# A change to a kernel

A Trainium2 kernel in raw Bass. Each change is traced through the code before it is run; then its result is given, and at the end why.

## The inputs

From the reference program:

~~~python
kernel_name = 'mk_cond_resid_d4_seqx_r2_c711b4'
~~~

The reference program's inputs, by name, type and shape:

~~~text
x: float32 [2, 2048, 512]
itok_B_0_63: int32 [2]
itok_B_0_7: int32 [2]
itok_B_0_8: int32 [2]
itok_B_0_3: int32 [2]
L0_cond_W: float32 [64, 512, 512]
L0_cond_b: float32 [64, 512]
L1_cond_wi: float32 [2048, 512]
L1_cond_wo: float32 [512, 2048]
L1_cond_common_wi_a: float32 [16, 512]
L1_cond_common_wi_b: float32 [2048, 16]
L1_cond_common_wo_a: float32 [16, 2048]
L1_cond_common_wo_b: float32 [512, 16]
L1_cond_experts_wi_a: float32 [8, 16, 512]
L1_cond_experts_wi_b: float32 [8, 2048, 16]
L1_cond_experts_wo_a: float32 [8, 16, 2048]
L1_cond_experts_wo_b: float32 [8, 512, 16]
L2_cond_W1: float32 [10, 512, 128]
L2_cond_b1: float32 [10, 128]
L2_cond_W2: float32 [10, 128, 512]
L2_cond_b2: float32 [10, 512]
L2_cond_gamma: float32 [10, 512]
L2_cond_beta: float32 [10, 512]
L3_cond_lora_A: float32 [4, 16, 512]
L3_cond_lora_B: float32 [4, 512, 16]
L3_cond_lang_embed: float32 [4, 512]
~~~

## The kernel

This version passes the check below. Parts that the changes do not touch are left out, as marked.

~~~python
from contextlib import ExitStack
import concourse.bass as bass
from concourse import mybir
F32 = mybir.dt.float32
F16 = mybir.dt.float16
I32 = mybir.dt.int32
ALU = mybir.AluOpType
ACT = mybir.ActivationFunctionType
P = 128
D = 512
F = 2048
NB = 2
T = 512
GROUPS = 8
PER_SEQ = GROUPS // NB
DC = D // P
FC = F // P
RANK = 16
R2 = 2 * RANK
R6 = 3 * R2
W0_SCALE = 64.0
HIDDEN_SCALE = 16.0
WO_SCALE = 64.0
# ... lines 24 to 33 left out
STAGE_SLOTS = 6
HIDDEN_SLOTS = 3
SUM_SLOTS = 2
B2_AT, GAMMA_AT, BETA_AT, B1_AT, VEC2 = 0, DC, 2 * DC, 3 * DC, 3 * DC + 1
def staging_plan():
    plan = {(0, -1): [("W0", 0, k) for k in range(DC)]
            + [("WiA", 0, 0), ("WiB", 0, 0), ("WoB", 0, 0), ("WoA", 0, 0)]
            + [("w", 0, u) for u in range(4)]}
    later = [("W1", 0, 0), ("W2", 0, 0), ("B3", 0, 0)] + [("W0", 1, k) for k in range(DC)]
# ... lines 43 to 56 stand in the diff
        plan[PER_SEQ, k] = [("w", 1, 2 * k + 4), ("w", 1, 2 * k + 5)]
    return plan
def build(nc, x, ids, w0, b0, wi, wo, wi_a, wi_b, wo_a, wo_b, w1, w2, vec2, a3, b3, emb, out):
    plan = staging_plan()
    order = [item for place in plan.values() for item in place]
    at = {item: n for n, item in enumerate(order)}
    plain = [item for item in order if item[0] != "w"]
    plain_at = {item: n for n, item in enumerate(plain)}
    ctx = ExitStack()
    with ctx:
        def sb(name, shape, dt=F32):
            return ctx.enter_context(nc.sbuf_tensor(name, shape, dt))
        def sem(name):
            return ctx.enter_context(nc.semaphore(name))
        wi_h, wi_l = (sb(f"wi_{p}", [P, FC, DC, P], F16) for p in "hl")
        wo_h, wo_l = (sb(f"wo_{p}", [P, FC, D], F16) for p in "hl")
        w0_h, w0_l = (sb(f"w0_{p}", [P, NB, DC, D], F16) for p in "hl")
        w1_h, w1_l = (sb(f"w1_{p}", [P, NB, DC, P], F16) for p in "hl")
        w2_h, w2_l = (sb(f"w2_{p}", [P, NB, D], F16) for p in "hl")
# ... lines 76 to 79 left out
        a3_s = sb("a3_s", [P, NB, DC, R2], F16)
        b3_s = sb("b3_s", [R6, NB, D], F16)
        stage = sb("stage", [P, STAGE_SLOTS, D])
        wsum = sb("wsum", [P, SUM_SLOTS, D])
        x_in = sb("x_in", [P, DC, T])
        x_h, x_l = (sb(f"x_{p}", [P, DC, T], F16) for p in "hl")
        x1 = sb("x1", [P, DC, T])
        x1_h, x1_l = (sb(f"x1_{p}", [P, DC, T], F16) for p in "hl")
        hid_h, hid_l = (sb(f"hid_{p}", [P, HIDDEN_SLOTS, T], F16) for p in "hl")
        x2 = sb("x2", [P, DC, T])
        x23_h, x23_l = (sb(f"x23_{p}", [P, DC, T], F16) for p in "hl")
        y = sb("y", [P, DC, T])
        o = sb("o", [P, DC, T])
        up_h, up_l = (sb(f"up_{p}", [P, T], F16) for p in "hl")
        total = sb("total", [P, T])
        up = total
        total_h, total_l = (sb(f"total_{p}", [P, T], F16) for p in "hl")
        rstd = sb("rstd", [P, T])
        low_s = sb("low_s", [R6, T], F16)
        b0_s = sb("b0_s", [P, NB, DC])
        vec2_s = sb("vec2_s", [P, NB, VEC2])
        emb_s = sb("emb_s", [P, NB, DC])
# ... lines 102 to 104 left out
        ones = sb("ones", [P, P], F16)
        eps = sb("eps", [P, 1])
        acc = [ctx.enter_context(nc.psum_tensor(f"acc{m}", [P, T], F32)) for m in range(DC)]
        hid = [ctx.enter_context(nc.psum_tensor(f"hid{m}", [P, T], F32)) for m in range(2)]
# ... lines 109 to 115 stand in the diff
        l0_done = sem("l0_done")
        hid_done = sem("hid_done")
# ... lines 118 to 124 stand in the diff
        x_high = sem("x_high")
        x1_full = sem("x1_full")
        hid_high = sem("hid_high")
# ... lines 128 to 134 stand in the diff
        x3_high = sem("x3_high")
        low_high = sem("low_high")
        out_biased = sem("out_biased")
# ... lines 138 to 141 left out
        tile_done = sem("tile_done")
        a3_low = sem("a3_low")
        x_low = sem("x_low")
        x1_high = sem("x1_high")
        x1_low = sem("x1_low")
        hid_low = sem("hid_low")
        x2_full = sem("x2_full")
# ... lines 149 to 156 stand in the diff
        x3_full = sem("x3_full")
        x3_low = sem("x3_low")
        low_low = sem("low_low")
        out_ready = sem("out_ready")
# ... lines 161 to 163 left out
        def plain_tile(item):
# ... lines 165 to 174 left out
            dst, scale, first = {
                "WiA": (wi_a_s[:, b, :], WI_A_SCALE, 2 * R2), "WiB": (wi_b_s[:, b, t], WI_B_SCALE, R2),
                "WoA": (wo_a_s[:, b, t], WO_A_SCALE, 2 * R2), "WoB": (wo_b_s[:, b, :], WO_B_SCALE, R2),
                "B3": (b3_s[:, b, :], B3_SCALE, 2 * R2)}[name]
            return scale, src[0:R6], dst, dst, slice(first, first + R2)
# ... lines 180 to 186 stand in the diff
                [sp.value_load(ids_s[0:1, NB * n + b:NB * n + b + 1], min_val=0, max_val=most[n] - 1)
                 for b in range(NB)] for n in range(4))
            def load_stage(item):
# ... lines 190 to 202 left out
                else:
                    rows = R6
                    src = {"WiA": lambda: wi_a[expert[b]], "WiB": lambda: wi_b[expert[b], :, t],
                           "WoA": lambda: wo_a[expert[b], :, t], "WoB": lambda: wo_b[expert[b]],
                           "B3": lambda: b3[lora[b]]}[name]()
                if n >= STAGE_SLOTS:
                    sp.wait_ge(tile_done, n - STAGE_SLOTS + 1)
                sp.dma_start(stage[0:rows, slot, :], src).then_inc(stage_in[slot], 16)
# ... lines 211 to 222 stand in the diff
                sp.dma_start(emb_s[:, b, :], emb[lora[b]]).then_inc(small_in, 16)
                sp.dma_start(a3_in[:, b, :, :], a3[lora[b]]).then_inc(small_in, 16)
            for item in plan[0, -1][DC:]:
                load_stage(item)
            load_x(1)
            for k in range(FC):
                for item in plan[0, k]:
# ... lines 230 to 247 stand in the diff
            pool.memset(ones[:, :], 1.0 / D).then_inc(const_set, 1)
            pool.memset(eps[:, :], LN_EPS).then_inc(const_set, 1)
            pool.wait_ge(const_set, 1)
# ... lines 251 to 262 left out
        def _(pe):
            def three(dst, weights, data, first=True, last=True):
                (wh, wl), (xh, xl) = weights, data
                pe.matmul(dst, wh, xh, start=first, stop=False)
                pe.matmul(dst, wh, xl, start=False, stop=False)
                return pe.matmul(dst, wl, xh, start=False, stop=last)
            def merge_lora(b, u):
                k = u // 2
                if (b, u) != (0, 0):
                    last_unit = ("w", b, u - 1) if u else ("w", b - 1, 2 * FC - 1)
                    pe.wait_ge(tile_done, at[last_unit] + 1)
                part = k * P // D
                for item in ([("WiA", b, 0), ("WiB", b, part)] if u % 2 == 0 else [("WoA", b, part), ("WoB", b, 0)]):
                    pe.wait_ge(tile_done, at[item] + 1)
                f = slice(k * P, (k + 1) * P)
                if u % 2 == 0:
                    for c in range(DC):
                        d = slice(c * P, (c + 1) * P)
                        last = pe.matmul(merge[:, d], wi_a_s[:, b, d], wi_b_s[:, b, f], start=True, stop=True)
# ... lines 282 to 294 stand in the diff
                for c in range(DC):
# ... lines 296 to 340 stand in the diff
                elif k >= 2:
                    pe.wait_ge(hid_low, FC * s + k - 1)
                if prep:
                    pe.wait_ge(merged_low, 2 * FC * b + 2 * k + 1)
                for c in range(DC):
                    last = three(hid[k % 2][:, :], (wi_h[:, k, c, :], wi_l[:, k, c, :]),
                                 (x1_h[:, c, :], x1_l[:, c, :]), c == 0, c == DC - 1)
                last.then_inc(hid_done, 1)
            def second_product(s, b, k, prep, tail):
                pe.wait_ge(hid_low, FC * s + k + 1)
                if k == 0 and tail:
                    pe.wait_ge(x2_full, DC * s)
                if prep:
                    pe.wait_ge(merged_low, 2 * FC * b + 2 * k + 2)
                slot = k % HIDDEN_SLOTS
                for m in range(DC):
                    d = slice(m * P, (m + 1) * P)
                    last = three(acc[m][:, :], (wo_h[:, k, d], wo_l[:, k, d]),
# ... lines 359 to 370 stand in the diff
                    if prep and k < FC - 2:
# ... lines 372 to 393 stand in the diff
                step(s, 0, False, True, 0)
            step(PER_SEQ, 1, True, True, 0)
# ... lines 396 to 409 stand in the diff
                n = at[item]
                if item[0] == "W0":
                    act.wait_ge(eye_added, DC * item[1] + item[2] + 1)
                else:
                    act.wait_ge(stage_in[n % STAGE_SLOTS], 16 * (n // STAGE_SLOTS + 1))
                scale, src, high, _, _ = plain_tile(item)
                act.activation(high, src, ACT.Copy, scale=scale).then_inc(plain_high, 1)
            def high_a3(b):
                act.wait_ge(small_in, 16 * 4 * NB)
                act.activation(a3_s[:, b, :, 0:RANK], a3_in[:, b, :, :], ACT.Copy, scale=A3_SCALE)\
                    .then_inc(a3_high, 1)
            def high_merged(b, u):
                n = 2 * FC * b + u
                act.wait_ge(tile_done, at["w", b, u] + 1)
# ... lines 424 to 534 stand in the diff
            step(PER_SEQ, 1, True, True, 0, True)
            with act.Fori(PER_SEQ + 1, GROUPS - 1) as s:
# ... lines 537 to 555 stand in the diff
                _, b, c = item
                n = at[item]
                dve.wait_ge(stage_in[n % STAGE_SLOTS], 16 * (n // STAGE_SLOTS + 1))
                part = stage[:, n % STAGE_SLOTS, c * P:(c + 1) * P]
                dve.tensor_tensor(part, part, ident[:, :], ALU.add).then_inc(eye_added, 1)
            def low_plain(item):
                dve.wait_ge(plain_high, plain_at[item] + 1)
                scale, src, high, low, rows = plain_tile(item)
                dve.scalar_tensor_tensor(low[rows], src[rows], scale, high[rows], ALU.mult, ALU.subtract)\
                    .then_inc(tile_done, 1)
            def low_a3(b):
                dve.wait_ge(a3_high, b + 1)
                dve.scalar_tensor_tensor(a3_s[:, b, :, RANK:R2], a3_in[:, b, :, :], A3_SCALE, a3_s[:, b, :, 0:RANK],
                                         ALU.mult, ALU.subtract).then_inc(a3_low, 1)
            def sum_unit(b, u):
                n = 2 * FC * b + u
                slot = at["w", b, u]
                dve.wait_ge(stage_in[slot % STAGE_SLOTS], 16 * (slot // STAGE_SLOTS + 1))
                dve.wait_ge(merge_done, n + 1)
                if n >= SUM_SLOTS:
                    dve.wait_ge(merged_low, n - SUM_SLOTS + 1)
                dve.scalar_tensor_tensor(wsum[:, n % SUM_SLOTS, :], stage[:, slot % STAGE_SLOTS, :],
                                         HIDDEN_SCALE if u % 2 == 0 else WO_SCALE, merge[:, :],
                                         ALU.mult, ALU.add).then_inc(tile_done, 1)
            def split_x(s):
# ... lines 581 to 593 stand in the diff
                dve.wait_ge(x1_high, DC * s + m + 1)
                dve.tensor_tensor(x1_l[:, m, :], x1[:, m, :], x1_h[:, m, :], ALU.subtract).then_inc(x1_low, 1)
            def low_hidden(s, k):
# ... lines 597 to 706 stand in the diff
                step(s, 0, False, True, True)
            step(PER_SEQ, 1, True, True, True)
            with dve.Fori(PER_SEQ + 1, GROUPS - 1) as s:
# ... lines 710 to 733 stand in the diff
           L2_cond_W1, L2_cond_b1, L2_cond_W2, L2_cond_b2, L2_cond_gamma, L2_cond_beta,
           L3_cond_lora_A, L3_cond_lora_B, L3_cond_lang_embed):
# ... lines 736 to 741 left out
        both = [np.concatenate([common, e], axis=0) for e in experts]
# ... lines 743 to 776 left out
~~~

## The check

Each version is built for the chip and then run in the instruction-level simulator with its race detector on. The run must end, and the outputs must be finite and agree with the reference within bounds. A version can fail by a data race, a semaphore race, a deadlock, NaN or inf, wrong values, a read of memory that it has not written, or a refusal by the build. The simulator fills memory that was never written with NaN and refuses most reads of bytes that still belong to an earlier tile. The race detector takes semaphore waits and drains, with what follows from them, as order. Queue order serves between TensorE's matmuls and transposes, except in the row-tile case below; on another engine it does not order a compute instruction's write after an earlier compute instruction's read, whatever the distance. It also counts as data races, when nothing orders them, two engines on one PSUM bank and 32-partition quadrant, reads included; two matmuls from different row tiles of one tiling mode into one bank and quadrant; and two Pool instructions in which different Q7 cores both read or both write the same 16 partitions, the cores being counted from each operand's start partition. A wait on an engine's compute instruction covers its earlier compute instructions. Most reads of SBUF or PSUM bytes last written under another tensor's name are refused, padding included.

## Change 1, to the kernel above

~~~diff
--- before.py
+++ after.py
@@ -43,14 +43,12 @@
     later += [("WiA", 1, 0), ("WoB", 1, 0)] + [(n, 1, j) for j in range(4) for n in ("WiB", "WoA")]
     later += [("W1", 1, 0), ("W2", 1, 0), ("B3", 1, 0)]
     for k in range(FC):
-        plan[0, k] = []
+        plan[0, k] = [("w", 0, 2 * k + 4), ("w", 0, 2 * k + 5)] if k < FC - 2 else []
         if k in (1, 5, 9):
             plan[0, k] += [("WiB", 0, k // 4 + 1), ("WoA", 0, k // 4 + 1)]
         elif k > 1:
             plan[0, k] += later[:2]
             later = later[2:]
-        if k < FC - 2:
-            plan[0, k] += [("w", 0, 2 * k + 4), ("w", 0, 2 * k + 5)]
     assert not later
     plan[PER_SEQ, -1] = [("w", 1, u) for u in range(4)]
     for k in range(FC - 2):
@@ -109,7 +107,10 @@
         side = ctx.enter_context(nc.psum_tensor("side", [P, T], F32))
         merge = ctx.enter_context(nc.psum_tensor("merge", [P, T], F32))
         l0_bank = [hid[0], hid[1], side, hid[0]]
+        whole = (slice(0, T), side, [side] * DC, side, side, side)
+        halves = [(slice(h * T // 2, (h + 1) * T // 2), hid[0], acc, hid[1], side, merge) for h in range(2)]
         small_in = sem("small_in")
+        x0_in = [sem(f"x0_in{c}") for c in range(DC)]
         x_loaded = sem("x_loaded")
         stage_in = [sem(f"stage_in{n}") for n in range(STAGE_SLOTS)]
         stored = sem("stored")
@@ -118,7 +119,7 @@
         chunk_done = sem("chunk_done")
         up_done = sem("up_done")
         down_done = sem("down_done")
-        stat_done = sem("stat_done")
+        stat_done = [sem(f"stat_done{n}") for n in range(2)]
         low_done = sem("low_done")
         lora_done = sem("lora_done")
         merge_done = sem("merge_done")
@@ -128,7 +129,7 @@
         x2_high = sem("x2_high")
         up_full = sem("up_full")
         adapted = sem("adapted")
-        total_high = sem("total_high")
+        total_high = [sem(f"total_high{n}") for n in range(2)]
         squared = sem("squared")
         std_done = sem("std_done")
         scaled = sem("scaled")
@@ -149,8 +150,8 @@
         x2_low = sem("x2_low")
         up_low = sem("up_low")
         y_full = sem("y_full")
-        summed = sem("summed")
-        total_low = sem("total_low")
+        summed = [sem(f"summed{n}") for n in range(2)]
+        total_low = [sem(f"total_low{n}") for n in range(2)]
         centred = sem("centred")
         rstd_done = sem("rstd_done")
         normed = sem("normed")
@@ -180,7 +181,8 @@
         @block.sync
         def _(sp):
             sp.dma_start(ids_s[:, :], ids[:, :]).then_inc(stored, 16)
-            sp.dma_start(x_in[:, :, :], x[0]).then_inc(x_loaded, 16)
+            for c in range(2):
+                sp.dma_start(x_in[:, c, :], x[0, :, c, :]).then_inc(x0_in[c], 16)
             sp.wait_ge(stored, 16)
             most = (w0.shape[0], wi_a.shape[0], w1.shape[0], a3.shape[0])
             cat, expert, language, lora = (
@@ -211,12 +213,15 @@
             def load_x(s):
                 sp.wait_ge(x_low, DC * s)
                 sp.dma_start(x_in[:, :, :], x[s]).then_inc(x_loaded, 16)
-            def store(t):
+            def store(t, group, at):
                 for m in range(DC):
                     sp.wait_ge(out_ready, DC * t + m + 1)
-                    sp.dma_start(out[t, :, m, :], o[:, m, :]).then_inc(stored, 16)
+                    sp.dma_start(out[group, :, m, at[0]], o[:, m, at[0]]).then_inc(stored, 16)
             for item in plan[0, -1][:DC]:
                 load_stage(item)
+                if item[2] < 2:
+                    c = item[2] + 2
+                    sp.dma_start(x_in[:, c, :], x[0, :, c, :]).then_inc(x0_in[c], 16)
             for b in range(NB):
                 sp.dma_start(b0_s[:, b, :], b0[cat[b]]).then_inc(small_in, 16)
                 sp.dma_start(vec2_s[:, b, :], vec2[language[b]]).then_inc(small_in, 16)
@@ -230,18 +235,19 @@
                     load_stage(item)
             with sp.Fori(1, PER_SEQ) as s:
                 load_x(s + 1)
-                store(s - 1)
+                store(s - 1, s - 1, whole)
             for k in range(-1, FC - 2):
                 for item in plan[PER_SEQ, k]:
                     load_stage(item)
             load_x(PER_SEQ + 1)
-            store(PER_SEQ - 1)
+            store(PER_SEQ - 1, PER_SEQ - 1, whole)
             with sp.Fori(PER_SEQ + 1, GROUPS - 1) as s:
                 load_x(s + 1)
-                store(s - 1)
-            store(GROUPS - 2)
-            store(GROUPS - 1)
-            sp.wait_ge(stored, 16 + 16 * DC * GROUPS)
+                store(s - 1, s - 1, whole)
+            store(GROUPS - 2, GROUPS - 2, whole)
+            for h in range(2):
+                store(GROUPS - 1 + h, GROUPS - 1, halves[h])
+            sp.wait_ge(stored, 16 + 16 * DC * (GROUPS + 1))
         @block.gpsimd
         def _(pool):
             pool.memset(ident[:, :], 0.0).then_inc(const_set, 1)
@@ -282,13 +288,12 @@
                 else:
                     last = pe.matmul(merge[:, :], wo_a_s[:, b, f], wo_b_s[:, b, :], start=True, stop=True)
                 last.then_inc(merge_done, 1)
-            def layer0(s, b, m, tail):
+            def layer0(s, b, m):
                 if m == 0:
                     pe.wait_ge(x_high, DC * s + DC)
                     pe.wait_ge(x_low, DC * s + DC)
                     pe.wait_ge(tile_done, at["W0", b, DC - 1] + 1)
-                    if tail:
-                        pe.wait_ge(hid_low, FC * s)
+                    pe.wait_ge(hid_low, FC * s)
                 if m == 3:
                     pe.wait_ge(x1_full, DC * s + 1)
                 d = slice(m * P, (m + 1) * P)
@@ -296,45 +301,63 @@
                     last = three(l0_bank[m][:, :], (w0_h[:, b, c, d], w0_l[:, b, c, d]),
                                  (x_h[:, c, :], x_l[:, c, :]), c == 0, c == DC - 1)
                 last.then_inc(l0_done, 1)
-            def adapter_up(t, b, drained):
+            def first_layer0(b):
+                for c in range(DC):
+                    pe.wait_ge(x_high, c + 1)
+                    pe.wait_ge(x_low, c + 1)
+                    pe.wait_ge(tile_done, at["W0", b, c] + 1)
+                    for m in range(DC):
+                        d = slice(m * P, (m + 1) * P)
+                        last = three(acc[m][:, :], (w0_h[:, b, c, d], w0_l[:, b, c, d]),
+                                     (x_h[:, c, :], x_l[:, c, :]), c == 0, c == DC - 1)
+                        if c == DC - 1:
+                            last.then_inc(l0_done, 1)
+            def adapter_up(t, b, where):
                 pe.wait_ge(x2_high, DC * t + DC)
                 pe.wait_ge(x2_low, DC * t + DC)
                 pe.wait_ge(tile_done, at["W1", b, 0] + 1)
-                pe.wait_ge(*drained)
+                cols, bank = where[:2]
                 for c in range(DC):
-                    last = three(side[:, :], (w1_h[:, b, c, :], w1_l[:, b, c, :]),
-                                 (x23_h[:, c, :], x23_l[:, c, :]), c == 0, c == DC - 1)
+                    last = three(bank[:, cols], (w1_h[:, b, c, :], w1_l[:, b, c, :]),
+                                 (x23_h[:, c, cols], x23_l[:, c, cols]), c == 0, c == DC - 1)
                 last.then_inc(up_done, 1)
-            def adapter_down(t, b, m):
+            def adapter_down(t, b, m, where):
                 if m == 0:
                     pe.wait_ge(up_full, 2 * t + 2)
                     pe.wait_ge(up_low, t + 1)
                     pe.wait_ge(tile_done, at["W2", b, 0] + 1)
-                else:
+                elif where is whole:
                     pe.wait_ge(adapted, DC * t + m)
                 d = slice(m * P, (m + 1) * P)
-                three(side[:, :], (w2_h[:, b, d], w2_l[:, b, d]), (up_h[:, :], up_l[:, :])).then_inc(down_done, 1)
-            def statistic(t, n):
-                pe.wait_ge(total_low, 2 * t + n + 1)
-                pe.matmul(side[:, :], ones[:, :], total_h[:, :], start=True, stop=False)
-                pe.matmul(side[:, :], ones[:, :], total_l[:, :], start=False, stop=True).then_inc(stat_done, 1)
-            def lora_low(t, b):
+                cols, banks = where[0], where[2]
+                three(banks[m][:, cols], (w2_h[:, b, d], w2_l[:, b, d]), (up_h[:, cols], up_l[:, cols]))\
+                    .then_inc(down_done, 1)
+            def statistic(t, n, where):
+                pe.wait_ge(total_low[n], t + 1)
+                cols, bank = where[0], where[3 + n]
+                pe.matmul(bank[:, cols], ones[:, :], total_h[:, cols], start=True, stop=False)
+                pe.matmul(bank[:, cols], ones[:, :], total_l[:, cols], start=False, stop=True).then_inc(stat_done[n], 1)
+            def lora_low(t, b, where):
                 pe.wait_ge(x3_high, DC * t + DC)
                 pe.wait_ge(x3_low, DC * t + DC)
                 pe.wait_ge(a3_low, b + 1)
+                cols, bank = where[0], where[5]
                 for c in range(DC):
-                    pe.matmul(side[0:R2, :], a3_s[:, b, c, :], x23_h[:, c, :], start=c == 0, stop=False)
-                    last = pe.matmul(side[0:R2, :], a3_s[:, b, c, :], x23_l[:, c, :], start=False, stop=c == DC - 1)
+                    pe.matmul(bank[0:R2, cols], a3_s[:, b, c, :], x23_h[:, c, cols], start=c == 0, stop=False)
+                    last = pe.matmul(bank[0:R2, cols], a3_s[:, b, c, :], x23_l[:, c, cols], start=False,
+                                     stop=c == DC - 1)
                 last.then_inc(low_done, 1)
-            def lora_up(t, b, m):
+            def lora_up(t, b, m, where):
                 if m == 0:
                     pe.wait_ge(low_high, 2 * t + 2)
                     pe.wait_ge(low_low, t + 1)
                     pe.wait_ge(tile_done, at["B3", b, 0] + 1)
-                else:
+                elif where is whole:
                     pe.wait_ge(out_biased, DC * t + m)
                 d = slice(m * P, (m + 1) * P)
-                pe.matmul(side[:, :], b3_s[:, b, d], low_s[:, :], start=True, stop=True).then_inc(lora_done, 1)
+                cols, banks = where[0], where[2]
+                pe.matmul(banks[m][:, cols], b3_s[:, b, d], low_s[:, cols], start=True, stop=True)\
+                    .then_inc(lora_done, 1)
             def first_product(s, b, k, prep):
                 if k == 0:
                     pe.wait_ge(x1_low, DC * s + DC)
@@ -359,12 +382,17 @@
                                  (hid_h[:, slot, :], hid_l[:, slot, :]), k == 0, k == FC - 1)
                 last.then_inc(chunk_done, 1)
             def step(s, b, prep, tail, tail_b):
-                for m in range(DC):
-                    layer0(s, b, m, tail)
+                t = s - 1
+                if not tail:
+                    first_layer0(b)
+                for m in range(DC):
+                    if tail:
+                        layer0(s, b, m)
                     if prep:
                         merge_lora(b, m)
                 if tail:
-                    adapter_up(s - 1, tail_b, (x1_full, DC * s + 3))
+                    pe.wait_ge(x1_full, DC * s + 3)
+                    adapter_up(t, tail_b, whole)
                 for k in range(FC + 2):
                     if k < FC:
                         first_product(s, b, k, prep)
@@ -372,22 +400,22 @@
                         merge_lora(b, 2 * k + 4)
                     if tail:
                         if k in (1, 2, 3):
-                            adapter_down(s - 1, tail_b, (0, 1, 3)[k - 1])
+                            adapter_down(t, tail_b, (0, 1, 3)[k - 1], whole)
                         if k == 11:
-                            lora_low(s - 1, tail_b)
+                            lora_low(t, tail_b, whole)
                         if k in (12, 13):
-                            lora_up(s - 1, tail_b, 2 * (k - 12))
+                            lora_up(t, tail_b, 2 * (k - 12), whole)
                     if k >= 2:
                         second_product(s, b, k - 2, prep, tail)
                     if prep and k < FC - 2:
                         merge_lora(b, 2 * k + 5)
                     if tail:
                         if k == 2:
-                            adapter_down(s - 1, tail_b, 2)
-                        if k in (4, 7):
-                            statistic(s - 1, (k - 4) // 3)
+                            adapter_down(t, tail_b, 2, whole)
+                        if k in (4, 6):
+                            statistic(t, (k - 4) // 2, whole)
                         if k in (12, 13):
-                            lora_up(s - 1, tail_b, 2 * (k - 12) + 1)
+                            lora_up(t, tail_b, 2 * (k - 12) + 1, whole)
             pe.wait_ge(const_set, 4)
             step(0, 0, True, False, None)
             with pe.Fori(1, PER_SEQ) as s:
@@ -396,14 +424,19 @@
             with pe.Fori(PER_SEQ + 1, GROUPS) as s:
                 step(s, 1, False, True, 1)
             t, b = GROUPS - 1, NB - 1
-            adapter_up(t, b, (out_biased, DC * t))
-            for m in range(DC):
-                adapter_down(t, b, m)
-            statistic(t, 0)
-            statistic(t, 1)
-            lora_low(t, b)
-            for m in range(DC):
-                lora_up(t, b, m)
+            for h in range(2):
+                adapter_up(t + h, b, halves[h])
+            for h in range(2):
+                for m in range(DC):
+                    adapter_down(t + h, b, m, halves[h])
+            for n in range(2):
+                for h in range(2):
+                    statistic(t + h, n, halves[h])
+            for h in range(2):
+                lora_low(t + h, b, halves[h])
+            for h in range(2):
+                for m in range(DC):
+                    lora_up(t + h, b, m, halves[h])
         @block.scalar
         def _(act):
             def high_plain(item):
@@ -424,111 +457,128 @@
                 high = wi_h[:, u // 2].rearrange("p c f -> p (c f)") if u % 2 == 0 else wo_h[:, u // 2, :]
                 act.activation(high, wsum[:, n % SUM_SLOTS, :], ACT.Copy).then_inc(merged_high, 1)
             def split_x(s):
-                act.wait_ge(x_loaded, 16 * s + 16)
+                act.wait_ge(x_loaded, 16 * s)
                 for c in range(DC):
                     act.activation(x_h[:, c, :], x_in[:, c, :], ACT.Copy).then_inc(x_high, 1)
-            def high_x2(t):
+            def high_x2(t, where):
+                cols = where[0]
                 for m in range(DC):
                     act.wait_ge(x2_full, DC * t + m + 1)
-                    act.activation(x23_h[:, m, :], x2[:, m, :], ACT.Copy).then_inc(x2_high, 1)
-            def leave_layer0(s, b, m):
+                    act.activation(x23_h[:, m, cols], x2[:, m, cols], ACT.Copy).then_inc(x2_high, 1)
+            def leave_layer0(s, b, m, banks):
                 act.wait_ge(l0_done, DC * s + m + 1)
-                act.activation(x1[:, m, :], l0_bank[m][:, :], ACT.Identity, bias=b0_s[:, b, m:m + 1],
+                act.activation(x1[:, m, :], banks[m][:, :], ACT.Identity, bias=b0_s[:, b, m:m + 1],
                                scale=1.0 / W0_SCALE).then_inc(x1_full, 1)
-            def adapter_relu(t, b):
+            def adapter_relu(t, b, where):
                 act.wait_ge(up_done, t + 1)
+                cols, bank = where[:2]
                 for dst in (up, up_h):
-                    act.activation(dst[:, :], side[:, :], ACT.Relu, bias=vec2_s[:, b, B1_AT:B1_AT + 1],
+                    act.activation(dst[:, cols], bank[:, cols], ACT.Relu, bias=vec2_s[:, b, B1_AT:B1_AT + 1],
                                    scale=1.0 / W1_SCALE).then_inc(up_full, 1)
             def high_hidden(s, k, later):
                 act.wait_ge(hid_done, FC * s + k + 1)
                 if later or k >= HIDDEN_SLOTS:
                     act.wait_ge(chunk_done, FC * s + k - HIDDEN_SLOTS + 1)
                 act.activation(hid_h[:, k % HIDDEN_SLOTS, :], hid[k % 2][:, :], ACT.Relu).then_inc(hid_high, 1)
-            def leave_adapter(t, b, m):
+            def leave_adapter(t, b, m, where):
                 act.wait_ge(down_done, DC * t + m + 1)
-                act.activation(y[:, m, :], side[:, :], ACT.Identity, bias=vec2_s[:, b, B2_AT + m:B2_AT + m + 1],
+                cols, banks = where[0], where[2]
+                act.activation(y[:, m, cols], banks[m][:, cols], ACT.Identity, bias=vec2_s[:, b, B2_AT + m:B2_AT + m + 1],
                                scale=1.0 / W2_SCALE).then_inc(adapted, 1)
-            def high_total(t, n):
-                act.wait_ge(summed, 6 * t + 3 * n + 3)
-                act.activation(total_h[:, :], total[:, :], ACT.Copy).then_inc(total_high, 1)
-            def square(t):
-                act.wait_ge(stored, 16 + 16 * DC * t)
+            def high_total(t, n, where):
+                cols = where[0]
+                act.wait_ge(summed[n], 3 * t + 3)
+                act.activation(total_h[:, cols], total[:, cols], ACT.Copy).then_inc(total_high[n], 1)
+            def square(t, group, where):
+                cols = where[0]
+                act.wait_ge(stored, 16 + 16 * DC * group)
                 for m in range(DC):
                     act.wait_ge(centred, DC * t + m + 1)
-                    act.activation(o[:, m, :], y[:, m, :], ACT.Square).then_inc(squared, 1)
-            def std(t):
-                act.wait_ge(stat_done, 2 * t + 2)
-                act.activation(rstd[:, :], side[:, :], ACT.Sqrt, bias=eps[:, :]).then_inc(std_done, 1)
-            def scale_and_shift(t, b):
+                    act.activation(o[:, m, cols], y[:, m, cols], ACT.Square).then_inc(squared, 1)
+            def std(t, where):
+                cols, bank = where[0], where[4]
+                act.wait_ge(stat_done[1], t + 1)
+                act.activation(rstd[:, cols], bank[:, cols], ACT.Sqrt, bias=eps[:, :]).then_inc(std_done, 1)
+            def scale_and_shift(t, b, where):
+                cols = where[0]
                 for m in range(DC):
                     act.wait_ge(normed, DC * t + m + 1)
-                    act.activation(y[:, m, :], y[:, m, :], ACT.Identity,
+                    act.activation(y[:, m, cols], y[:, m, cols], ACT.Identity,
                                    bias=vec2_s[:, b, BETA_AT + m:BETA_AT + m + 1],
                                    scale=vec2_s[:, b, GAMMA_AT + m:GAMMA_AT + m + 1]).then_inc(scaled, 1)
-            def high_x3(t):
+            def high_x3(t, where):
+                cols = where[0]
                 for m in range(DC):
                     act.wait_ge(x3_full, DC * t + m + 1)
-                    act.activation(x23_h[:, m, :], y[:, m, :], ACT.Copy).then_inc(x3_high, 1)
-            def high_low_rank(t):
+                    act.activation(x23_h[:, m, cols], y[:, m, cols], ACT.Copy).then_inc(x3_high, 1)
+            def high_low_rank(t, where):
+                cols, bank = where[0], where[5]
                 act.wait_ge(low_done, t + 1)
                 for first in (0, 2 * R2):
-                    act.activation(low_s[first:first + R2, :], side[0:R2, :], ACT.Copy).then_inc(low_high, 1)
-            def leave_lora(t, b, m):
+                    act.activation(low_s[first:first + R2, cols], bank[0:R2, cols], ACT.Copy).then_inc(low_high, 1)
+            def leave_lora(t, b, m, where):
+                cols, banks = where[0], where[2]
                 act.wait_ge(lora_done, DC * t + m + 1)
-                act.activation(o[:, m, :], side[:, :], ACT.Identity, bias=emb_s[:, b, m:m + 1],
+                act.activation(o[:, m, cols], banks[m][:, cols], ACT.Identity, bias=emb_s[:, b, m:m + 1],
                                scale=1.0 / (A3_SCALE * B3_SCALE)).then_inc(out_biased, 1)
-            def staged(place):
-                for item in plan.get(place, []):
-                    if item[0] == "w":
-                        high_merged(item[1], item[2])
-                    else:
-                        if item[0] == "B3":
-                            high_a3(item[1])
+            def plain(b, k):
+                for item in plan[PER_SEQ * b, k]:
+                    if item[0] == "B3":
+                        high_a3(item[1])
+                    if item[0] != "w":
                         high_plain(item)
             def step(s, b, prep, tail, tail_b, more):
+                t = s - 1
                 if tail:
-                    high_x2(s - 1)
-                for m in range(DC):
-                    leave_layer0(s, b, m)
+                    high_x2(t, whole)
+                for m in range(DC):
+                    leave_layer0(s, b, m, l0_bank if tail else acc)
                     if prep:
                         high_merged(b, m)
                 if tail:
-                    adapter_relu(s - 1, tail_b)
+                    adapter_relu(t, tail_b, whole)
                 for k in range(FC):
                     high_hidden(s, k, tail)
-                    if prep:
-                        staged((PER_SEQ * b, k))
+                    if prep and k < FC - 2:
+                        high_merged(b, 2 * k + 4)
                     if tail:
-                        if k == 1:
-                            leave_adapter(s - 1, tail_b, 0)
+                        if k in (1, 2, 3):
+                            leave_adapter(t, tail_b, (0, 1, 3)[k - 1], whole)
+                        if k == 3:
+                            high_total(t, 0, whole)
+                        if k == 5:
+                            square(t, t, whole)
+                        if k == 6:
+                            high_total(t, 1, whole)
+                        if k == 7:
+                            std(t, whole)
+                        if k == 8:
+                            scale_and_shift(t, tail_b, whole)
+                        if k == 9:
+                            high_x3(t, whole)
+                        if k == 11:
+                            high_low_rank(t, whole)
+                        if k in (12, 13):
+                            leave_lora(t, tail_b, 2 * (k - 12), whole)
+                    if prep and k < FC - 2:
+                        high_merged(b, 2 * k + 5)
+                    if tail:
                         if k == 2:
-                            leave_adapter(s - 1, tail_b, 1)
-                            leave_adapter(s - 1, tail_b, 2)
-                        if k == 3:
-                            leave_adapter(s - 1, tail_b, 3)
-                        if k in (4, 7):
-                            high_total(s - 1, (k - 4) // 3)
-                        if k == 5:
-                            square(s - 1)
-                        if k == 8:
-                            std(s - 1)
-                        if k == 9:
-                            scale_and_shift(s - 1, tail_b)
-                        if k == 10:
-                            high_x3(s - 1)
-                        if k == 11:
-                            high_low_rank(s - 1)
+                            leave_adapter(t, tail_b, 2, whole)
                         if k in (12, 13):
-                            leave_lora(s - 1, tail_b, 2 * (k - 12))
-                            leave_lora(s - 1, tail_b, 2 * (k - 12) + 1)
+                            leave_lora(t, tail_b, 2 * (k - 12) + 1, whole)
+                    if prep and k < FC and (PER_SEQ * b, k) in plan:
+                        plain(b, k)
                     if k == 14 and more:
                         split_x(s + 1)
+            for c, item in enumerate(plan[0, -1][:DC]):
+                act.wait_ge(x0_in[c], 16)
+                act.activation(x_h[:, c, :], x_in[:, c, :], ACT.Copy).then_inc(x_high, 1)
+                high_plain(item)
+            for item in plan[0, -1][DC:2 * DC]:
+                high_plain(item)
             act.wait_ge(small_in, 16 * 4 * NB)
             act.wait_ge(const_set, 4)
-            split_x(0)
-            for item in plan[0, -1][:2 * DC]:
-                high_plain(item)
             step(0, 0, True, False, None, True)
             with act.Fori(1, PER_SEQ) as s:
                 step(s, 0, False, True, 0, True)
@@ -537,19 +587,30 @@
                 step(s, 1, False, True, 1, True)
             step(GROUPS - 1, 1, False, True, 1, False)
             t, b = GROUPS - 1, NB - 1
-            high_x2(t)
-            adapter_relu(t, b)
-            for m in range(DC):
-                leave_adapter(t, b, m)
-            high_total(t, 0)
-            square(t)
-            high_total(t, 1)
-            std(t)
-            scale_and_shift(t, b)
-            high_x3(t)
-            high_low_rank(t)
-            for m in range(DC):
-                leave_lora(t, b, m)
+            for h in range(2):
+                high_x2(t + h, halves[h])
+            for h in range(2):
+                adapter_relu(t + h, b, halves[h])
+            for h in range(2):
+                for m in range(DC):
+                    leave_adapter(t + h, b, m, halves[h])
+            for h in range(2):
+                high_total(t + h, 0, halves[h])
+            for h in range(2):
+                square(t + h, t, halves[h])
+            for h in range(2):
+                high_total(t + h, 1, halves[h])
+            for h in range(2):
+                std(t + h, halves[h])
+            for h in range(2):
+                scale_and_shift(t + h, b, halves[h])
+            for h in range(2):
+                high_x3(t + h, halves[h])
+            for h in range(2):
+                high_low_rank(t + h, halves[h])
+            for h in range(2):
+                for m in range(DC):
+                    leave_lora(t + h, b, m, halves[h])
         @block.vector
         def _(dve):
             def add_eye(item):
@@ -581,13 +642,16 @@
                 for c in range(DC):
                     dve.wait_ge(x_high, DC * s + c + 1)
                     dve.tensor_tensor(x_l[:, c, :], x_in[:, c, :], x_h[:, c, :], ALU.subtract).then_inc(x_low, 1)
-            def leave_layer1(t, m):
-                dve.wait_ge(chunk_done, FC * t + FC)
-                dve.scalar_tensor_tensor(x2[:, m, :], acc[m][:, :], 1.0 / (HIDDEN_SCALE * WO_SCALE), x1[:, m, :],
-                                         ALU.mult, ALU.add).then_inc(x2_full, 1)
-            def low_x2(t, m):
+            def leave_layer1(t, m, done, where):
+                cols = where[0]
+                dve.wait_ge(chunk_done, done)
+                dve.scalar_tensor_tensor(x2[:, m, cols], acc[m][:, cols], 1.0 / (HIDDEN_SCALE * WO_SCALE),
+                                         x1[:, m, cols], ALU.mult, ALU.add).then_inc(x2_full, 1)
+            def low_x2(t, m, where):
+                cols = where[0]
                 dve.wait_ge(x2_high, DC * t + m + 1)
-                dve.tensor_tensor(x23_l[:, m, :], x2[:, m, :], x23_h[:, m, :], ALU.subtract).then_inc(x2_low, 1)
+                dve.tensor_tensor(x23_l[:, m, cols], x2[:, m, cols], x23_h[:, m, cols], ALU.subtract)\
+                    .then_inc(x2_low, 1)
             def split_x1(s, m):
                 dve.wait_ge(x1_full, DC * s + m + 1)
                 dve.tensor_copy(x1_h[:, m, :], x1[:, m, :]).then_inc(x1_high, 1)
@@ -597,110 +661,135 @@
                 dve.wait_ge(hid_high, FC * s + k + 1)
                 dve.scalar_tensor_tensor(hid_l[:, k % HIDDEN_SLOTS, :], hid[k % 2][:, :], 0.0,
                                          hid_h[:, k % HIDDEN_SLOTS, :], ALU.max, ALU.subtract).then_inc(hid_low, 1)
-            def adapter_low(t):
+            def adapter_low(t, where):
+                cols = where[0]
                 dve.wait_ge(up_full, 2 * t + 2)
-                dve.tensor_tensor(up_l[:, :], up[:, :], up_h[:, :], ALU.subtract).then_inc(up_low, 1)
-            def add_x2(t, m):
+                dve.tensor_tensor(up_l[:, cols], up[:, cols], up_h[:, cols], ALU.subtract).then_inc(up_low, 1)
+            def add_x2(t, m, where):
+                cols = where[0]
                 dve.wait_ge(adapted, DC * t + m + 1)
-                dve.tensor_tensor(y[:, m, :], y[:, m, :], x2[:, m, :], ALU.add).then_inc(y_full, 1)
-            def add_chunks(t, n, src, ready):
-                dve.wait_ge(ready, DC * t + 2)
-                dve.tensor_tensor(total[:, :], src[:, 0, :], src[:, 1, :], ALU.add).then_inc(summed, 1)
-                for m in (2, 3):
-                    dve.wait_ge(ready, DC * t + m + 1)
-                    dve.wait_ge(summed, 6 * t + 3 * n + m - 1)
-                    dve.tensor_tensor(total[:, :], total[:, :], src[:, m, :], ALU.add).then_inc(summed, 1)
-            def low_total(t, n):
-                dve.wait_ge(total_high, 2 * t + n + 1)
-                dve.tensor_tensor(total_l[:, :], total[:, :], total_h[:, :], ALU.subtract).then_inc(total_low, 1)
-            def centre(t):
-                dve.wait_ge(stat_done, 2 * t + 1)
-                for m in range(DC):
-                    dve.tensor_tensor(y[:, m, :], y[:, m, :], side[:, :], ALU.subtract).then_inc(centred, 1)
-            def normalise(t):
+                dve.tensor_tensor(y[:, m, cols], y[:, m, cols], x2[:, m, cols], ALU.add).then_inc(y_full, 1)
+            def add_chunk(t, n, m, where):
+                cols = where[0]
+                src, ready = ((y, y_full), (o, squared))[n]
+                dve.wait_ge(ready, DC * t + m + 1)
+                if m == 1:
+                    so_far = src[:, 0, cols]
+                else:
+                    so_far = total[:, cols]
+                    dve.wait_ge(summed[n], 3 * t + m - 1)
+                dve.tensor_tensor(total[:, cols], so_far, src[:, m, cols], ALU.add).then_inc(summed[n], 1)
+            def low_total(t, n, where):
+                cols = where[0]
+                dve.wait_ge(total_high[n], t + 1)
+                dve.tensor_tensor(total_l[:, cols], total[:, cols], total_h[:, cols], ALU.subtract)\
+                    .then_inc(total_low[n], 1)
+            def centre(t, where):
+                cols, bank = where[0], where[3]
+                dve.wait_ge(stat_done[0], t + 1)
+                for m in range(DC):
+                    dve.tensor_tensor(y[:, m, cols], y[:, m, cols], bank[:, cols], ALU.subtract).then_inc(centred, 1)
+            def invert(t, where):
+                cols = where[0]
                 dve.wait_ge(std_done, t + 1)
-                dve.reciprocal(rstd[:, :], rstd[:, :]).then_inc(rstd_done, 1)
+                dve.reciprocal(rstd[:, cols], rstd[:, cols]).then_inc(rstd_done, 1)
+            def normalise(t, where):
+                cols = where[0]
                 dve.wait_ge(rstd_done, t + 1)
                 for m in range(DC):
-                    dve.tensor_tensor(y[:, m, :], y[:, m, :], rstd[:, :], ALU.mult).then_inc(normed, 1)
-            def add_x3(t):
+                    dve.tensor_tensor(y[:, m, cols], y[:, m, cols], rstd[:, cols], ALU.mult).then_inc(normed, 1)
+            def add_x3(t, where):
+                cols = where[0]
                 for m in range(DC):
                     dve.wait_ge(scaled, DC * t + m + 1)
-                    dve.tensor_tensor(y[:, m, :], y[:, m, :], x2[:, m, :], ALU.add).then_inc(x3_full, 1)
-            def low_x3(t):
+                    dve.tensor_tensor(y[:, m, cols], y[:, m, cols], x2[:, m, cols], ALU.add).then_inc(x3_full, 1)
+            def low_x3(t, where):
+                cols = where[0]
                 for m in range(DC):
                     dve.wait_ge(x3_high, DC * t + m + 1)
-                    dve.tensor_tensor(x23_l[:, m, :], y[:, m, :], x23_h[:, m, :], ALU.subtract).then_inc(x3_low, 1)
-            def low_low_rank(t):
+                    dve.tensor_tensor(x23_l[:, m, cols], y[:, m, cols], x23_h[:, m, cols], ALU.subtract)\
+                        .then_inc(x3_low, 1)
+            def low_low_rank(t, where):
+                cols, bank = where[0], where[5]
                 dve.wait_ge(low_high, 2 * t + 2)
-                dve.tensor_tensor(low_s[R2:2 * R2, :], side[0:R2, :], low_s[0:R2, :], ALU.subtract)\
+                dve.tensor_tensor(low_s[R2:2 * R2, cols], bank[0:R2, cols], low_s[0:R2, cols], ALU.subtract)\
                     .then_inc(low_low, 1)
-            def add_out(t, m):
+            def add_out(t, m, where):
+                cols = where[0]
                 dve.wait_ge(out_biased, DC * t + m + 1)
-                dve.tensor_tensor(o[:, m, :], o[:, m, :], y[:, m, :], ALU.add).then_inc(out_ready, 1)
-            def staged(place):
-                for item in plan.get(place, []):
-                    if item[0] == "w":
-                        sum_unit(item[1], item[2])
-                    else:
-                        if item[0] == "W0":
-                            add_eye(item)
-                        if item[0] == "B3":
-                            low_a3(item[1])
+                dve.tensor_tensor(o[:, m, cols], o[:, m, cols], y[:, m, cols], ALU.add).then_inc(out_ready, 1)
+            def plain(b, k):
+                for item in plan[PER_SEQ * b, k]:
+                    if item[0] == "W0":
+                        add_eye(item)
+                    if item[0] == "B3":
+                        low_a3(item[1])
+                    if item[0] != "w":
                         low_plain(item)
             def step(s, b, prep, tail, more):
                 t = s - 1
                 if tail:
                     for m in range(DC):
-                        leave_layer1(t, m)
+                        leave_layer1(t, m, FC * s, whole)
                 for m in range(DC):
                     if prep:
                         sum_unit(b, m)
                     if tail:
-                        low_x2(t, m)
+                        low_x2(t, m, whole)
                     split_x1(s, m)
                 for k in range(FC):
+                    if prep and k < FC - 2:
+                        sum_unit(b, 2 * k + 4)
                     low_hidden(s, k)
-                    if prep:
-                        staged((PER_SEQ * b, k))
                     if tail:
                         if k == 0:
-                            adapter_low(t)
+                            adapter_low(t, whole)
                         if k == 2:
-                            add_x2(t, 0)
-                            add_x2(t, 1)
+                            add_x2(t, 0, whole)
+                            add_x2(t, 1, whole)
                         if k == 3:
-                            add_x2(t, 2)
-                            add_x2(t, 3)
-                            add_chunks(t, 0, y, y_full)
-                        if k in (4, 7):
-                            low_total(t, (k - 4) // 3)
+                            add_chunk(t, 0, 1, whole)
+                            for m in (2, 3):
+                                add_x2(t, m, whole)
+                                add_chunk(t, 0, m, whole)
+                        if k == 4:
+                            low_total(t, 0, whole)
                         if k == 5:
-                            centre(t)
+                            centre(t, whole)
                         if k == 6:
-                            add_chunks(t, 1, o, squared)
+                            for m in range(1, DC):
+                                add_chunk(t, 1, m, whole)
+                            low_total(t, 1, whole)
+                        if k == 7:
+                            invert(t, whole)
                         if k == 8:
-                            normalise(t)
+                            normalise(t, whole)
                         if k == 9:
-                            add_x3(t)
+                            add_x3(t, whole)
                         if k == 10:
-                            low_x3(t)
+                            low_x3(t, whole)
                         if k == 11:
-                            low_low_rank(t)
+                            low_low_rank(t, whole)
                         if k == 12:
-                            add_out(t, 0)
+                            add_out(t, 0, whole)
                         if k == 13:
-                            add_out(t, 1)
-                            add_out(t, 2)
+                            add_out(t, 1, whole)
+                            add_out(t, 2, whole)
                         if k == 14:
-                            add_out(t, 3)
+                            add_out(t, 3, whole)
+                    if prep and k < FC - 2:
+                        sum_unit(b, 2 * k + 5)
+                    if prep and (PER_SEQ * b, k) in plan:
+                        plain(b, k)
                     if k == 14 and more:
                         split_x(s + 1)
             dve.wait_ge(const_set, 4)
-            for item in plan[0, -1][:DC]:
+            for c, item in enumerate(plan[0, -1][:DC]):
                 add_eye(item)
-            split_x(0)
-            for item in plan[0, -1][:2 * DC]:
+                dve.wait_ge(x_high, c + 1)
+                dve.tensor_tensor(x_l[:, c, :], x_in[:, c, :], x_h[:, c, :], ALU.subtract).then_inc(x_low, 1)
+                low_plain(item)
+            for item in plan[0, -1][DC:2 * DC]:
                 low_plain(item)
             step(0, 0, True, False, True)
             with dve.Fori(1, PER_SEQ) as s:
@@ -710,24 +799,40 @@
                 step(s, 1, False, True, True)
             step(GROUPS - 1, 1, False, True, False)
             t = GROUPS - 1
-            for m in range(DC):
-                leave_layer1(t, m)
-            for m in range(DC):
-                low_x2(t, m)
-            adapter_low(t)
-            for m in range(DC):
-                add_x2(t, m)
-            add_chunks(t, 0, y, y_full)
-            low_total(t, 0)
-            centre(t)
-            add_chunks(t, 1, o, squared)
-            low_total(t, 1)
-            normalise(t)
-            add_x3(t)
-            low_x3(t)
-            low_low_rank(t)
-            for m in range(DC):
-                add_out(t, m)
+            for h in range(2):
+                for m in range(DC):
+                    leave_layer1(t + h, m, FC * GROUPS, halves[h])
+            for h in range(2):
+                for m in range(DC):
+                    low_x2(t + h, m, halves[h])
+            for h in range(2):
+                adapter_low(t + h, halves[h])
+            for h in range(2):
+                for m in range(DC):
+                    add_x2(t + h, m, halves[h])
+                    if m:
+                        add_chunk(t + h, 0, m, halves[h])
+            for h in range(2):
+                low_total(t + h, 0, halves[h])
+            for h in range(2):
+                centre(t + h, halves[h])
+            for h in range(2):
+                for m in range(1, DC):
+                    add_chunk(t + h, 1, m, halves[h])
+            for h in range(2):
+                low_total(t + h, 1, halves[h])
+            for h in range(2):
+                invert(t + h, halves[h])
+                normalise(t + h, halves[h])
+            for h in range(2):
+                add_x3(t + h, halves[h])
+            for h in range(2):
+                low_x3(t + h, halves[h])
+            for h in range(2):
+                low_low_rank(t + h, halves[h])
+            for h in range(2):
+                for m in range(DC):
+                    add_out(t + h, m, halves[h])
 def kernel(x, itok_B_0_63, itok_B_0_7, itok_B_0_8, itok_B_0_3, L0_cond_W, L0_cond_b, L1_cond_wi, L1_cond_wo,
            L1_cond_common_wi_a, L1_cond_common_wi_b, L1_cond_common_wo_a, L1_cond_common_wo_b,
            L1_cond_experts_wi_a, L1_cond_experts_wi_b, L1_cond_experts_wo_a, L1_cond_experts_wo_b,
~~~

### Trace

1. The hunks in order.
 - Plan: in `plan[0, k]` the two "w" units now come before the plain items.
 - Allocation: `whole` and `halves` tuples, `x0_in[4]`; `stat_done`, `total_high`, `summed`, `total_low` become pairs.
 - SP: x[0] loaded by chunk on `x0_in[c]`; `store` by column range; final `stored` count 16+16·4·9.
 - PE: `first_layer0` into `acc`; adapter, statistic and LoRA functions take `where`; the second statistic moves to k=6; the last tail runs in two halves.
 - ACT: the same parameters, `plain` replaces `staged`, earlier stages, first x chunks interleaved, halved tail.
 - DVE: `add_chunk`, `invert`, moved `sum_unit` calls, halved tail.

2. Does the order of `tile_done` increments still match `at`? DVE in step 0 at k=2 runs `sum_unit(0, 8)`, `low_hidden`, `sum_unit(0, 9)`, then `plain(0, 2)`. The plan has ("w",0,8), ("w",0,9), then `later[:2]`. The orders agree. At k=14 and 15 no "w" exists and only `plain` runs. For b=1 the entries `plan[4, k]` hold only "w" units, which `plain` skips. The count is kept.

3. Could the moved `sum_unit(b, 2k+4)`, now ahead of `low_hidden(k)`, make a cycle? It needs `merge_done` 2k+5 of that sequence. PE issues `merge_lora(b, 2 * k + 4)` after `first_product(k)`, which waits at most for `hid_low` FC·s+k-1, from `low_hidden(k-2)`. The LoRA part for k=2 (u=8, part 1) is staged in `plan[0, 1]`, finished by DVE at the end of k=1. For k=6 (part 2) it is in `plan[0, 5]`, and for k=10 in `plan[0, 9]`. ACT reaches `high_merged` after `high_hidden(k)`, whose `hid_done` is already on its way. No cycle shows in the printed waits; the body that raises `merged_low` is left out.

4. Who writes `x_in` before the first reads? Chunks 0 and 1 are issued before the ids wait, chunks 2 and 3 after W0 items 0 and 1. ACT waits `x0_in[c]` at 16, one DMA per semaphore, before copying `x_in[:, c, :]`. DVE waits `x_high` c+1 before subtracting, which follows from that. `load_x(1)` waits `x_low` 4, after both readers. `split_x(s)` now waits 16·s: for s=1, one whole load, 16. The numbers fit.

5. `first_layer0` writes acc0 to acc3, accumulating each bank over c, with one group per bank. At c=0 it waits `x_high` 1, `x_low` 1 and W0 0. ACT reads `acc[m]` after `l0_done` m+1. Could ACT read acc0 while PE writes it again? The next write is `second_product` at k=2, behind `hid_low`, hence behind `x1_low` 4, which follows every ACT read through `x1_full`. Bank 0 is not touched by PE in between: the writes to acc1 go to another bank. This closes.

6. The ordinary tail with `whole`: `bank` is `side` everywhere. Statistic 1 at k=6 overwrites `side` after DVE's `centre` read it. It waits `total_low[1]` t+1, raised by DVE after `centre`, and a wait covers that engine's earlier work. The chain for k=6 is `squared`, three `add_chunk`, `summed[1]` 3t+3, `total_high[1]`, `total_low[1]`. ACT's `square` at k=5 waits `centred`, from DVE at k=5, which needs `hid_done` for k=5, and PE reaches that after statistic 0. `total` is rewritten by `add_chunk(t, 1, 1)` after ACT read it, through `squared`. `std` at ACT k=7 and `invert` at DVE k=7 follow. Nothing is left open here.

7. The halved end. `halves` is
 `[(slice(h * T // 2, (h + 1) * T // 2), hid[0], acc, hid[1], side, merge) for h in range(2)]`.
 Only the slice depends on h: 0:256 for h=0 and 256:512 for h=1. Both halves use hid[0] for the up product. `hid[0]` is [128, 512] fp32, 2 KiB per partition, so both halves lie in one bank, on all four quadrants. With t=7, the semaphore counts are those of groups 7 and 8.

8. Question: does anything hold PE's `adapter_up(8)` away from ACT's `adapter_relu(7)`? PE for h=1 has
 `pe.wait_ge(x2_high, DC * t + DC)`, with t=8, so 36; `pe.wait_ge(x2_low, 36)`; and W1, long done.
 The old `pe.wait_ge(*drained)` is gone from the function, and the end puts nothing in its place. ACT for h=0 has `act.wait_ge(up_done, t + 1)`, value 8, met by the last matmul of h=0 alone. It then runs two activations over `bank[:, cols]`, hid[0] columns 0:256.
 The producers of `x2_high` 33 to 36 are ACT's `high_x2(8)`, before either `adapter_relu`. `x2_low` 33 to 36 come from DVE's `low_x2(8)`, before `adapter_low`. So PE's waits are met without any relu, and ACT's wait is met without the second half's matmuls. PE writes hid[0] columns 256:512 while ACT reads columns 0:256 of it.

9. Do disjoint columns save it? The Trainium skill's page on PSUM says that two engines in one bank and 32-partition quadrant collide whatever columns they touch, and says to guard by bank and quadrant. The stated check counts this as a data race. In time: after h=0, PE runs twelve matmuls of 256 columns for h=1, and ACT starts its two reads as soon as `up_done` is 8, so the overlap is natural as well as unordered.

10. The other stages repeat the pattern. In `adapter_down` the wait on `adapted` stands under `elif where is whole`, false for both halves; PE writes acc0 columns 256:512 for h=1 on `up_full` 18 and `up_low` 9 while ACT's `leave_adapter(7, ...)` reads acc0 columns 0:256. `statistic(8, 0)` writes hid[1] while DVE's `centre(7)` may read it, after `stat_done[0]` 8. `lora_low` on `merge` and `lora_up` on `acc` are likewise. No column range of low_s, total or y crosses halves in SBUF, so the fault lies in PSUM banks only.

11. Weighing: no deadlock, wrong count or unwritten read appears in the reordered main part. The first fault is in the final tail: TensorE's second-half write of hid[0] against ScalarE's first-half read of the same bank, with no semaphore between them on any schedule. Values could still come out right in a simulator, since columns differ, but the race detector is expected to report this bank conflict.

Verdict before the run: it fails with a data race (chance of passing: 5 in 100).

### Result

The version failed with a data race.

~~~text
PsumBankConflict: PSUM bank conflict (core 0): Activation READ(hid0) and the earlier PE WRITE(hid0) both use PSUM bank 4, partitions 0-31, and nothing orders them: the earlier instruction is PE instruction #3920 and engine Activation is only synchronized with PE instructions through #3908.
Prior Instruction I-3370 :  PE Matmult out=[dt.float32@hid0_set+256:[[512, 128], [1, 256]]] in=[dt.float16@x23_h_set+1792:[[2048, 128], [1, 256]], dt.float16@w1_l_set+896:[[1024, 128], [1, 128]]] start_tensor_calc=False stop_tensor_calc=True tile_size=(128, 128) tile_position=(0, 0)  update:S[up_done]++1
Current Instruction I-4377 : ACT Activation wait:S[up_done]>=8 out=[dt.float32@total_set:[[512, 128], [1, 256]]] in=[dt.float32@hid0_set:[[512, 128], [1, 256]], dt.float32@vec2_s_set+25:[[26, 128], [1, 1]], 0.03125, 0] func=ActivationFunctionType.Relu  update:S[up_full]++1
~~~

## Trying a fix

Step 8 found it: ACT's relu waits `up_done` >= 8, covering PE through #3908, while #3920 ends the second half's writes to hid0. Each half needs its own banks at every stage, step 10's included; adding waits would serialize the halves.

~~~diff
--- before.py
+++ after.py
@@ -109,5 +109,6 @@
         l0_bank = [hid[0], hid[1], side, hid[0]]
         whole = (slice(0, T), side, [side] * DC, side, side, side)
-        halves = [(slice(h * T // 2, (h + 1) * T // 2), hid[0], acc, hid[1], side, merge) for h in range(2)]
+        halves = [(slice(0, T // 2), hid[0], acc, side, side, side),
+                  (slice(T // 2, T), hid[1], hid + [side, merge], merge, merge, merge)]
         small_in = sem("small_in")
         x0_in = [sem(f"x0_in{c}") for c in range(DC)]
~~~

Within each stage the halves now use different banks. Reuse between stages rests on existing waits: `up_full` 18 before the second down products, `total_low[0]` 8 after every adapter read, `total_low[1]` 8 after both `centre` calls, `x3_high` 32 after both `std` calls, and `low_low` 9 before the second `lora_up`. ACT and DVE also part banks in the low-rank stage. No count or allocation changes; the remaining risk is a later fault that this one hid. Chance of passing: 91 in 100.

The patched version passed the check.

The run bears out the cause and shows that the patch cures the fault; it was not run on a chip. No wait was added, and both halves remain. One phrase is too wide: "Each half needs its own banks at every stage". In `leave_layer1` both halves still read the same `acc` banks, safely, because DVE alone reads there and `up_low` 8 holds back the next writes. The same exception applies to "Within each stage the halves now use different banks". No single stage's new bank was tested alone.

## Why change 1 failed

The deciding rule is in the check and on the Trainium skill's PSUM page: two engines on one bank and quadrant collide, disjoint columns included. Before the change the last tail ran once over `side`, and waits such as `adapted` and `out_biased` stood between one read and the next write.

On a chip, the failing version would go wrong whenever the accesses overlap: that page gives `PSUM_COLLISION`, status 1004 and mostly wrong reads.

The trace in hindsight. Steps 8 and 9 decided it, and both hold: step 8 showed that neither engine was held by the other, and step 9 supplied the bank rule. The counts 36, 18, 9 and twelve matmuls agree with the code.

Step 10's further pairs, on `acc`, `hid[1]` and `merge`, follow from the printed waits, but the run stopped at the first conflict and did not report them. Two more pairs belong to them. PE's `statistic(8, 1)` could write `side` while ACT's `std(7)` reads it. ACT's `high_low_rank(8)` and DVE's `low_low_rank(7)` could both read `merge`, and reads by two engines count as well. The patched version parts the banks in all of these. Step 3 left the body raising `merged_low` open; the patch does not touch that ordering, and the simulator found no deadlock in it.

To carry over. When a tail is split by columns so that two halves overlap across engines, check that the halves use different PSUM banks, or different quadrants of a bank, or that a wait separates one half's accesses from those of another engine in the other half; disjoint columns of one bank and quadrant still collide.
